# A change to a kernel

A Trainium2 kernel in raw Bass. Each change is traced through the code before it is run; then its result is given, and at the end why.

## The inputs

The reference program's inputs, by name, type and shape:

~~~text
x: float32 [16, 128, 512]
ctx_2048: float32 [16, 128, 512]
mask_Bx1xSxS2_ff0: float32 [16, 1, 128, 128]
L0_xattn_Wq: float32 [512, 512]
L0_xattn_bq: float32 [512]
L0_xattn_Wk: float32 [512, 128]
L0_xattn_bk: float32 [128]
L0_xattn_Wv: float32 [512, 128]
L0_xattn_bv: float32 [128]
L0_xattn_Wo: float32 [512, 512]
L0_xattn_bo: float32 [512]
L0_xattn_gamma: float32 [512]
L0_xattn_beta: float32 [512]
L1_xattn_ln1_scale: float32 [512]
L1_xattn_ln1_offset: float32 [512]
L1_xattn_wq1: float32 [512, 2048]
L1_xattn_bq1: float32 [2048]
L1_xattn_wk1: float32 [512, 2048]
L1_xattn_bk1: float32 [2048]
L1_xattn_wv1: float32 [512, 2048]
L1_xattn_bv1: float32 [2048]
L1_xattn_wo1: float32 [2048, 512]
L1_xattn_bo1: float32 [512]
L1_xattn_bias_k1: float32 [1, 1, 16, 128]
L1_xattn_bias_v1: float32 [1, 1, 16, 128]
L1_xattn_ln2_scale: float32 [512]
L1_xattn_ln2_offset: float32 [512]
L1_xattn_wq2: float32 [512, 2048]
L1_xattn_bq2: float32 [2048]
L1_xattn_wk2: float32 [512, 2048]
L1_xattn_bk2: float32 [2048]
L1_xattn_wv2: float32 [512, 2048]
L1_xattn_bv2: float32 [2048]
L1_xattn_wo2: float32 [2048, 512]
L1_xattn_bo2: float32 [512]
L1_xattn_bias_k2: float32 [1, 1, 16, 128]
L1_xattn_bias_v2: float32 [1, 1, 16, 128]
L1_xattn_ln_mlp_scale: float32 [512]
L1_xattn_ln_mlp_offset: float32 [512]
L1_xattn_w_fc1: float32 [512, 2048]
L1_xattn_b_fc1: float32 [2048]
L1_xattn_w_fc2: float32 [2048, 512]
L1_xattn_b_fc2: float32 [512]
~~~

## The kernel

This version passes the check below. Parts that the changes do not touch are left out, as marked.

~~~python
from contextlib import ExitStack
import concourse.bass as bass
from concourse import mybir
P = 128
F32 = mybir.dt.float32
F32R = mybir.dt.float32r
ALU = mybir.AluOpType
ACT = mybir.ActivationFunctionType
AXX = mybir.AxisListType.X
PASSES = ((0, 0), (0, 1), (1, 0))
D = 512
C = D // P
HALVES = 2
SEQ = 8
TB = 2
BT = SEQ // TB
BTOK = BT * P
# ... lines 18 to 29 left out
PIECES = sum(len(parts) for _, parts in SPLIT_AT.values())
# ... lines 31 to 38 left out
FG = 8
Q_SLABS = G0 + LAYERS * G1 + FG // 2
V_SLABS = 1 + LAYERS * G1 + FG // 2
# ... lines 42 to 48 left out
COLS = COL_MLP_OFF + C
def build(nc, x, xT, cT, mask, wq, wk0, wk, wv0, wv, wo, vec, ident_in, gb_rows, bo_rows, bv_rows, biasv_rows, out):
    ctx = ExitStack()
    with ctx:
# ... lines 53 to 58 left out
        CT = sb("CT", [P, 2, C, SEQ * P], F32R)
        AT = sb("AT", [P, 2, C, SEQ * P], F32R)
        RAWS = [nc.alloc_sbuf_tensor_at(f"raw_{k}", [P, 2, C, SEQ * P], F32, offset=at + i * 8 * C * SEQ * P) for i, k in enumerate("cx")]
# ... lines 62 to 64 left out
        HF = sb("HF", [P, 2, BTOK])
# ... lines 66 to 93 left out
        VP = in_arena("VP", [P, SEQ, KV0, 32], F32, 16384)
        P0D = in_arena("P0D", [P, 1024], F32, 24576)
        Q0 = in_arena("Q0", [P, 2, 2, BTOK], F32R, 28672)
        CX0 = in_arena("CX0", [P, 3, 2, BTOK], F32R, 36864)
        KF = in_arena("KF", [P, TB, BTOK], F32, 36864)
# ... lines 99 to 104 left out
        Q = in_arena("Q", [P, BTOK], F32, 0)
# ... lines 106 to 108 left out
        PT = in_arena("PT", [P, BTOK], F32, 16576)
        CX = in_arena("CX", [P, 2, 2, BTOK], F32R, 18624)
        HB = in_arena("HB", [P, 2, 2, 2, BTOK], F32R, 32768)
        PS = ctx.enter_context(nc.psum_tensor("PS", [P, 8, 512], F32))
        BA, BB, BC, BD, BS, BPT, BPV = 0, 1, 2, 3, 4, 6, 7
        B0 = BC
        BANKS_MLP = (BS, BS + 1, BPT, BPV)
        BANKS_NEXT, BANKS_WARM, BANKS_LAST = (BA, BS, BS + 1, BPT), (BPV, BD, BB, BA), (BA, BB, BS, BS + 1)
        BANKS_FIRST, BANKS_TURN = (BA, BB, BPV, BS), (BA, BC, BD, BB)
        LAST_ROWS = (BS, BA, BS + 1, BPT)
# ... lines 119 to 121 left out
        ld_src = [[sem(f"ld_{k}_{p}") for p in range(2)] for k in ("c0", "x0", "c1", "x1")]
# ... lines 123 to 127 left out
        zeros_done = sem("zeros_done")
# ... lines 129 to 142 left out
        h_ps, gelu_done, h_hi, h_lo, m_ps, madd = (sem(n) for n in ("h_ps", "gelu_done", "h_hi", "h_lo", "m_ps", "madd"))
# ... lines 144 to 147 left out
        def source(i, p, a):
            return (CT, AT)[i % 2][:, a, 2 * p:2 * p + 2, i // 2 * BTOK:(i // 2 + 1) * BTOK]
        def raw_source(i, p):
            return RAWS[i % 2][:, 1, 2 * p:2 * p + 2, i // 2 * BTOK:(i // 2 + 1) * BTOK]
        def down_bank(gp, m, t, tail):
            if tail:
                return BPT + t % 2
            return BC + (t if gp or m >= 2 else t % 2)
# ... lines 156 to 170 left out
        def _(sp):
# ... lines 172 to 191 left out
            def load_half(hf):
# ... lines 193 to 235 left out
                for gp in range(1, FG // 2):
                    load_slabs(gp + LAYERS * G1)
                if more:
# ... lines 239 to 241 left out
                    sp.wait_ge(h_ps, (hf + 1) * FG * TB * 2 - 4)
# ... lines 243 to 248 left out
            def store(hf, tb):
                sp.wait_ge(madd, (hf + 1) * FG * TB * BT - (TB - 1 - tb) * 2 * BT)
# ... lines 251 to 266 left out
            for hf in range(HALVES):
                load_half(hf)
                store(hf, 0)
                if hf + 1 < HALVES:
                    sp.wait_ge(h_ps, (hf + 1) * FG * TB * 2)
# ... lines 272 to 279 left out
        def split(eng, hi_op, n, count, width=1024):
            eng.wait_ge(ld[n], count * 16 + 16)
            take_wait(eng)
            hi_op(W[:, n, 0, 0:width], RAW[:, n, 0:width]).then_inc(w_hi[n], 1)
            eng.wait_ge(w_hi[n], count + 1)
# ... lines 285 to 287 left out
        def _(pool):
            def copy_hi(out, in_):
                return nc.gpsimd.tensor_scalar(out, in_, 1.0, 0.0, ALU.mult, ALU.add)
            def psplit(n, count, width=1024):
                split(nc.gpsimd, copy_hi, n, count, width)
# ... lines 293 to 295 left out
            def clear():
                nc.gpsimd.memset(VP[:], 0.0).then_inc(zeros_done, 1)
# ... lines 298 to 307 left out
            for hf in range(HALVES):
# ... lines 309 to 319 left out
                def pieces(n, parts, s):
                    count = (nv if n in (1, 2) else nq) + (0 if s < 4 else 1 if s < 25 else G0)
                    if parts[0] == 0:
                        pool.wait_ge(ld[n], count * 16 + 16)
# ... lines 324 to 331 left out
                        elif hf:
                            pool.wait_ge(m_ps, hf * FG * TB * BT)
# ... lines 334 to 360 left out
                        norm(s + 1)
                    if s == STEPS0 - 2:
                        sub_rows(0, 0)
                    if s + 3 < STEPS0:
                        sub(s + 3)
                    if s in BO_AT:
                        add_bo_tile(BO_AT[s])
                    if s in SPLIT_AT:
                        n, parts = SPLIT_AT[s]
                        pieces(n, parts, s)
                def weights(n, h):
                    pool.wait_ge(rc_done, n * 2 + (h + 1))
                    nc.gpsimd.tensor_tensor(PR[:, :, 0:P], PR[:, :, 0:P],
                                            RC[:, 0, 0:BT].unsqueeze(2).to_broadcast([P, BT, P]),
                                            ALU.mult).then_inc(norm_done, 1)
                def add_layer_bo(ly, tb):
                    pool.wait_ge(ld_bo, (hf * 4 + ly) * 16 + 32)
                    pool.wait_ge(xn_done, norm_index(hf, ly) * TB + (tb + 1))
                    add_bo(tb)
                for ly in range(LAYERS):
                    b0 = half_units(hf, ly)
                    lq, lv = nq + G0 + ly * G1, nv + 1 + ly * G1
                    def even(g, first=False):
                        n = b0 + g * TB
                        weights(n, 0)
                        if first and ly == 0:
                            pool.wait_ge(o0_ps, (hf + 1) * ROWS0)
                        pool.wait_ge(o_ps, n * BT)
                        psplit(3, lq + g)
                        weights(n, 1)
                        if first and ly == 0:
                            add_layer_bo(0, 0)
                            sub_rows(0, 1)
                            add_layer_bo(0, 1)
                        if first and ly:
                            add_layer_bo(ly, 1)
                    def odd(g):
                        n = b0 + g * TB + 1
                        weights(n, 0)
                        pool.wait_ge(q_ps, n * 2 + 2)
                        psplit(0, lq + g + 1)
                        psplit(2, lv + g + 1)
                        weights(n, 1)
                    even(0, True)
                    odd(0)
                    with pool.Fori(1, G1 - 1, 1) as g:
                        even(g)
                        odd(g)
                    even(G1 - 1)
                    n = b0 + (NB1 - 1)
                    weights(n, 0)
                    if ly + 1 < LAYERS:
                        sub_rows(ly + 1, 0)
                    pool.wait_ge(q_ps, n * 2 + 2)
                    psplit(0, lq + G1)
                    if ly + 1 < LAYERS:
                        psplit(2, lv + G1)
                        weights(n, 1)
                        add_layer_bo(ly + 1, 0)
                        sub_rows(ly + 1, 1)
                    else:
                        weights(n, 1)
                lq, lv = nq + G0 + LAYERS * G1, nv + 1 + LAYERS * G1
                add_layer_bo(LAYERS, 0)
                psplit(2, lv)
                pool.wait_ge(o_ps, half_units(hf, LAYERS) * BT)
                psplit(3, lq)
                add_layer_bo(LAYERS, 1)
                if hf + 1 < HALVES:
                    clear()
        @block.tensor
        def _(pe):
            def triple(out, lhs, rhs, chunks, fresh=None, pieces=None):
                k, total = 0, chunks * len(PASSES)
                for c in range(chunks):
                    if fresh is not None:
                        pe.wait_ge(at_lo, fresh + (c + 1))
                    if pieces is not None and c % 2 == 0:
                        pe.wait_ge(src_lo[pieces[0]], pieces[1] * 2 + (c // 2 + 1))
                    for a, b in PASSES:
# ... lines 441 to 446 stand in the diff
                       lambda c, b: src[:, b, c, tb * BTOK:(tb + 1) * BTOK], C, fresh, pieces).then_inc(done, 1)
            def down(hf, gp, m, first=False, tiles=range(BT), tail=False):
                e, m0 = m % 2, hf * FG * TB + gp * 4
                w = W[:, 2 + e].rearrange("p a (h n) -> p a h n", n=D)
                pe.wait_ge(h_lo, m0 * 2 + (2 * m + 2))
                pe.wait_ge(w_ready[2 + e], (hf * Q_SLABS + G0 if e else hf * V_SLABS + 1) + LAYERS * G1 + gp + 1)
                for t in tiles:
                    if gp == 0 and m == 0 and t < 2:
                        pe.wait_ge(xadd, x_count(hf, half_units(hf, LAYERS)) + (t - 1))
                    elif gp == 0 and m < 2 or gp == 0 and m == 2 and t < 2:
                        pe.wait_ge(madd, m0 * BT + (m * BT + t - 1))
                    elif tail:
                        pe.wait_ge(madd, m0 * BT + (m * BT + t - 1))
                    elif gp or m > 2:
                        pe.wait_ge(madd, m0 * BT + (m * BT + t - 3))
                    triple(PS[:, down_bank(gp, m, t, tail), :], lambda f, a: HB[:, m % 2, f, a, t * P:(t + 1) * P],
                           lambda f, b: w[:, b, f, :], 2).then_inc(m_ps, 1)
            for hf in range(HALVES):
                nq, nv = hf * Q_SLABS, hf * V_SLABS
                u0, s0 = hf * UNITS0, hf * STEPS0
                x0 = hf * (ROWS0 + LAYERS * NB1 * BT)
                def k0(tb):
                    pe.wait_ge(w_ready[1], nv + 1)
                    if tb:
                        pe.wait_ge(vt_ev, (hf + 1) * TB)
                    elif hf:
                        pe.wait_ge(gelu_done, hf * FG * TB * 2)
                    w = W[:, 1, :, 0:C * P].rearrange("p a (c n) -> p a c n", n=P)
                    triple(PS[:, BB, :], lambda c, a: w[:, a, c, :],
                           lambda c, b: CT[:, b, c, tb * BTOK:(tb + 1) * BTOK], C, None, (2 * tb, hf)).then_inc(k0_ps, 1)
                def values0(tb):
                    pe.wait_ge(w_ready[2], nv + 1)
                    if tb:
                        pe.wait_ge(vt_ev, hf * TB + 1)
                    else:
                        pe.wait_ge(k0_hi, hf * TB + 1)
                    w = W[:, 2, :, 0:C * P].rearrange("p a (c n) -> p a c n", n=P)
                    triple(PS[:, BB, :], lambda c, a: w[:, a, c, :],
                           lambda c, b: CT[:, b, c, tb * BTOK:(tb + 1) * BTOK], C, None, (2 * tb, hf)).then_inc(vt_ps, 1)
                def turn0(tb):
                    if hf == 0 and tb == 0:
                        pe.wait_ge(ld_ident, 16)
                    pe.wait_ge(vt_ev, hf * TB + (tb + 1))
                    if tb:
                        pe.wait_ge(v0_ev, hf * TB + 1)
                    else:
                        pe.wait_ge(q0_lo, u0 + 1)
                    for b in range(BT):
                        ins = nc.tensor.transpose(PS[:, BA, b * P:(b + 1) * P], VT[:, tb, b * P:(b + 1) * P], IDENT[:])
                    ins.then_inc(v0_ps, 1)
                def q0(u, rows_done=0):
                    g, tb, j = u // 4, u // 2 % 2, u % 2
                    pe.wait_ge(w_ready[0], nq + (g + 1))
                    if u:
                        pe.wait_ge(q0_lo, u0 + u)
                    elif hf:
                        pe.wait_ge(gelu_done, hf * FG * TB * 2)
                    if u == 1:
                        pe.wait_ge(v0_ev, (hf + 1) * TB)
                    if rows_done:
                        pe.wait_ge(xadd, x0 + rows_done)
                    project(BA, 0, 256, j * P, AT, tb, q0_ps, None, (2 * tb + 1, hf) if j == 0 and u < 4 else None)
                def s0_(s):
                    u, b = s // 4, s % 4
                    pe.wait_ge(q0_lo, u0 + (u + 1))
                    pe.wait_ge(k0_lo, hf * TB + (tile0(s) // BT + 1))
                    if s:
                        pe.wait_ge(z0, s0 + s)
                    elif hf:
                        pe.wait_ge(madd, hf * FG * TB * BT - BT)
                    for k, (a, c) in enumerate(PASSES):
                        for i in range(4):
                            rows = slice(32 * i, 32 * i + 32)
                            ins = nc.tensor.matmul(PS[:, B0 + i, 0:256],
                                                   Q0[rows, u % 2, a, b * P:(b + 1) * P],
                                                   KZ[rows, c, tile0(s), :, :], start=(k == 0), stop=(k == 2))
                    ins.then_inc(s0_ps, 1)
                def t0(s):
                    pe.wait_ge(norm0, s0 + (s + 1))
                    if s:
                        pe.wait_ge(t0_ev, s0 + s)
                    elif hf:
                        pe.wait_ge(madd, hf * FG * TB * BT)
                    for h in range(KV0):
                        ins = nc.tensor.transpose(PS[:, BPT + h // 4, h % 4 * P:(h % 4 + 1) * P],
                                                  P0[s % BUFS0][:, h * P:(h + 1) * P], IDENT[:])
                    ins.then_inc(t0_ps, 1)
                def pv0(s):
                    u, b = s // 4, s % 4
                    pe.wait_ge(t0_ev, s0 + (s + 1))
                    if s == 0:
                        pe.wait_ge(k0_hi, (hf + 1) * TB)
                    elif b == 0:
                        pe.wait_ge(cx0_lo, u0 + u)
                    for e in range(2):
                        for j in range(4):
                            ins = nc.tensor.matmul(PS[32 * j:32 * j + 32, BB, b * P:(b + 1) * P], VP[:, tile0(s), 2 * j + e, :],
                                                   PT0[s % 2][:, (2 * j + e) * P:(2 * j + e + 1) * P],
                                                   start=(e == 0), stop=(e == 1))
                    ins.then_inc(pv0_ps, 1)
                def out0(s):
                    n, t = ROWS_AT[s]
                    pe.wait_ge(cx0_lo, u0 + (2 * n + 2))
                    pe.wait_ge(w_ready[3], nq + (n // 2 + 1))
                    pe.wait_ge(q0_lo, u0 + 2 + sum(k < s for k in Q_AT))
                    if n or t:
                        pe.wait_ge(xadd, x0 + (n * BT + t))
                    w = W[:, 3].rearrange("p a (h n) -> p a h n", n=D)
                    triple(PS[:, BA, :], lambda h, a: CX0[:, (2 * n + h) % 3, a, t * P:(t + 1) * P],
                           lambda h, b: w[:, b, h, :], 2).then_inc(o0_ps, 1)
                def last_rows0(t, h):
                    w = W[:, 3].rearrange("p a (h n) -> p a h n", n=D)
                    for i, (a, b) in enumerate(PASSES):
                        ins = nc.tensor.matmul(PS[:, LAST_ROWS[t], :], CX0[:, h, a, t * P:(t + 1) * P], w[:, b, h, :],
                                               start=(h == 0 and i == 0), stop=(h == 1 and i == len(PASSES) - 1))
                    return ins
                def keys(n, tb, h, slab, bank=BB):
                    pe.wait_ge(k_ev, n * 2 + h)
                    if h == 0:
                        pe.wait_ge(w_ready[1], slab + 1)
                    project(bank, 1, 256, h * P, CT, tb, k_ps)
                def queries(n, tb, h, slab, fresh=None):
                    pe.wait_ge(q_ev, n * 2 + h)
                    if h == 0:
                        pe.wait_ge(w_ready[0], slab + 1)
                    project(BA, 0, 256, h * P, AT, tb, q_ps, fresh)
                def values(n, tb, slab, adds, parts=range(4)):
                    w = W[:, 2].rearrange("p a (c n) -> p a c n", n=256)
                    for p in parts:
                        i, b = p // 2, p % 2
                        if p == 0:
                            pe.wait_ge(w_ready[2], slab + 1)
                        if b == 0 and adds is not None:
                            pe.wait_ge(xadd, x_count(hf, n) + (i + adds))
                        t = (tb * BT + p) * P
                        ins = triple(PS[:, BC + i, b * 256:(b + 1) * 256], lambda c, a: CT[:, a, c, t:t + P],
                                     lambda c, b_: w[:, b_, c, :], C)
                        if b:
                            ins.then_inc(v_ps, 1)
# ... lines 586 to 591 stand in the diff
                s0_(0)
                turn0(0)
                if hf:
                    last_down((0, 1))
                s0_(1)
                values0(1)
                if hf:
                    last_down((2, 3))
                s0_(2)
                turn0(1)
                k0(1)
                q0(1)
                s0_(3)
                n1, w1 = half_units(hf, 0), nv + 1
                for s in range(STEPS0):
                    t0(s)
                    if s:
                        pv0(s - 1)
                    if s + 4 < STEPS0:
                        s0_(s + 4)
                    if s in Q_AT:
                        q0(Q_AT[s], sum(k < s for k in ROWS_AT))
                    if s in ROWS_AT:
                        out0(s)
                    if s == STEPS0 - 4:
                        pe.wait_ge(z0, s0 + STEPS0)
                        keys(n1, 0, 0, w1, BS)
                    if s == STEPS0 - 3:
                        values(n1, 0, w1, None, (0, 1))
                    if s == STEPS0 - 2:
                        values(n1, 0, w1, None, (2, 3))
                    if s == STEPS0 - 1:
                        keys(n1, 0, 1, w1, BS + 1)
                pe.wait_ge(w_ready[3], nq + G0)
                last_rows0(0, 0)
                last_rows0(1, 0)
                pv0(STEPS0 - 1)
                pe.wait_ge(k_ev, n1 * 2 + 2)
                last_rows0(2, 0)
                last_rows0(3, 0)
                pe.wait_ge(cx0_lo, u0 + UNITS0)
                for t in range(BT):
                    last_rows0(t, 1).then_inc(o0_ps, 1)
                def norm_t(i, tb, banks, chunks=range(C)):
                    t = i * TB + tb
                    pe.wait_ge(xn_done, t + 1)
                    for c in chunks:
                        for b in range(BT):
                            ins = nc.tensor.transpose(PS[:, banks[c], b * P:(b + 1) * P],
                                                      XN[:, b, c * P:(c + 1) * P], IDENT[:])
                        ins.then_inc(tr_ps, 1)
                def scores(n, h):
                    pe.wait_ge(q_ev, n * 2 + (h + 1))
                    pe.wait_ge(k_ev, n * 2 + (h + 1))
                    pe.wait_ge(exp_done, n * 2 + h)
                    for b in range(BT):
                        ins = nc.tensor.matmul(PS[:, BS + b // 2, b % 2 * 256:b % 2 * 256 + T1],
                                               Q[:, b * P:(b + 1) * P], K[:, h, b, 0:T1], start=True, stop=True)
                    ins.then_inc(s_ps, 1)
                def transposes(n, h):
                    pe.wait_ge(norm_done, n * 2 + (h + 1))
                    pe.wait_ge(t_ev, n * 2 + h)
                    for b in range(BT):
                        ins = nc.tensor.transpose(PS[:, BPT, b * P:(b + 1) * P], PR[:, b, 0:P], IDENT[:])
                    ins.then_inc(t_ps, 1)
                def weigh(n, tb, h):
                    pe.wait_ge(t_ev, n * 2 + (h + 1))
                    pe.wait_ge(v_ev, n * 2 + 2)
                    pe.wait_ge(cx_lo, n * 2 + h)
                    for b in range(BT):
                        ins = nc.tensor.matmul(PS[:, BPV, b * P:(b + 1) * P], V[:, tb, b, h * P:(h + 1) * P],
                                               PT[:, b * P:(b + 1) * P], start=True, stop=True)
                    ins.then_inc(pv_ps, 1)
                def rows(n, slab):
                    w = W[:, 3].rearrange("p a (h n) -> p a h n", n=D)
                    pe.wait_ge(cx_lo, n * 2 + 2)
                    pe.wait_ge(w_ready[3], slab + 1)
                    for t in range(BT):
                        if t < 2:
                            pe.wait_ge(v_ev, n * 2 + (t + 3))
                        else:
                            pe.wait_ge(xadd, x_count(hf, n) + (t - 1))
                        triple(PS[:, BC + t % 2, :], lambda h, a: CX[:, h, a, t * P:(t + 1) * P],
                               lambda h, b: w[:, b, h, :], 2).then_inc(o_ps, 1)
                def rows_part(t, h):
                    w = W[:, 3].rearrange("p a (h n) -> p a h n", n=D)
                    for i, (a, b) in enumerate(PASSES):
                        ins = nc.tensor.matmul(PS[:, BC + t % 2, :], CX[:, h, a, t * P:(t + 1) * P], w[:, b, h, :],
                                               start=(h == 0 and i == 0), stop=(h == 1 and i == len(PASSES) - 1))
                    return ins
                for ly in range(LAYERS):
                    b0 = half_units(hf, ly)
                    lq, lv = nq + G0 + ly * G1, nv + 1 + ly * G1
                    lk = lv
                    at_now = norm_index(hf, ly) * 8
                    def unit(g, tb):
                        n = b0 + g * TB + tb
                        scores(n, 0)
                        keys(n, tb, 1, lk + g)
                        queries(n, tb, 1, lq + g)
                        transposes(n, 0)
                        rows(n - 1, lq + g - (1 - tb))
                        weigh(n, tb, 0)
                        scores(n, 1)
                        keys(n + 1, 1 - tb, 0, lk + g + tb)
                        queries(n + 1, 1 - tb, 0, lq + g + tb)
                        transposes(n, 1)
                        values(n + 1, 1 - tb, lv + g + tb, -5)
                        weigh(n, tb, 1)
                    def first_unit():
                        for i in range(2):
                            pe.wait_ge(v_ev, b0 * 2 + (i + 1))
                            values(b0 + 1, 1, lv, None, (2 * i, 2 * i + 1))
                        pe.wait_ge(xadd, x_count(hf, b0))
                        norm_t(norm_index(hf, ly), 0, BANKS_FIRST)
                        queries(b0, 0, 0, lq, at_now)
                        scores(b0, 0)
                        queries(b0, 0, 1, lq)
                        keys(b0 + 1, 1, 0, lk)
                        transposes(b0, 0)
                        scores(b0, 1)
# ... lines 713 to 718 stand in the diff
                        weigh(b0, 0, 1)
                    def next_unit():
                        queries(b0, 0, 0, lq, at_now)
                        values(b0 + 1, 1, lv, -5, (0,))
                        scores(b0, 0)
                        queries(b0, 0, 1, lq)
                        pe.wait_ge(q_ev, b0 * 2 + 2)
                        pe.wait_ge(k_ev, b0 * 2 + 2)
                        norm_t(norm_index(hf, ly), 1, BANKS_WARM)
                        transposes(b0, 0)
                        values(b0 + 1, 1, lv, -5, (1,))
                        pe.wait_ge(at_lo, at_now + C + 1)
                        weigh(b0, 0, 0)
                        scores(b0, 1)
                        pe.wait_ge(at_lo, at_now + 2 * C)
                        keys(b0 + 1, 1, 0, lk)
                        queries(b0 + 1, 1, 0, lq)
                        transposes(b0, 1)
                        values(b0 + 1, 1, lv, -5, (2, 3))
                        weigh(b0, 0, 1)
                    def last_unit_to_layer():
                        g, n = G1 - 1, b0 + (NB1 - 1)
                        scores(n, 0)
                        keys(n, 1, 1, lk + g)
                        queries(n, 1, 1, lq + g)
                        transposes(n, 0)
                        rows(n - 1, lq + g)
                        weigh(n, 1, 0)
                        scores(n, 1)
                        keys(n + 1, 0, 0, lk + G1)
                        values(n + 1, 0, lv + G1, -5, (0, 1))
                        transposes(n, 1)
                        pe.wait_ge(t_ev, n * 2 + 2)
                        norm_t(norm_index(hf, ly + 1), 0, BANKS_NEXT)
                        weigh(n, 1, 1)
                        values(n + 1, 0, lv + G1, -5, (2, 3))
                        rows(n, lq + g)
                        keys(n + 1, 0, 1, lk + G1)
                    def last_unit_to_mlp():
                        g, n = G1 - 1, b0 + (NB1 - 1)
                        scores(n, 0)
                        keys(n, 1, 1, lk + g)
                        rows(n - 1, lq + g)
                        queries(n, 1, 1, lq + g)
                        transposes(n, 0)
                        scores(n, 1)
                        weigh(n, 1, 0)
                        norm_t(norm_index(hf, LAYERS), 0, BANKS_LAST, range(2))
                        pe.wait_ge(cx_lo, n * 2 + 1)
                        rows_part(0, 0)
                        rows_part(1, 0)
                        pe.wait_ge(exp_done, n * 2 + 2)
                        norm_t(norm_index(hf, LAYERS), 0, BANKS_LAST, range(2, C))
                        transposes(n, 1)
                        weigh(n, 1, 1)
                    if ly == 0:
                        first_unit()
                    else:
                        next_unit()
                    unit(0, 1)
                    with pe.Fori(1, G1 - 1, 1) as g:
                        unit(g, 0)
                        unit(g, 1)
                    unit(G1 - 1, 0)
                    if ly + 1 < LAYERS:
                        last_unit_to_layer()
                    else:
                        last_unit_to_mlp()
                lq, lv = nq + G0 + LAYERS * G1, nv + 1 + LAYERS * G1
                mlp_now = norm_index(hf, LAYERS) * 8
                def hidden(gp, m, first=False, blocks=range(2)):
                    e, tb, m0 = m % 2, m // 2, hf * FG * TB + gp * 4
                    pe.wait_ge(w_ready[e], (lv if e else lq) + gp + 1)
                    for f in blocks:
                        if m or not first:
                            pe.wait_ge(gelu_done, m0 * 2 + (2 * m + f - 1))
                        fresh = mlp_now + tb * C if first and e == 0 and f == 0 else None
                        project(BA + f, e, 256, f * P, AT, tb, h_ps, fresh)
                def last_rows():
                    n = half_units(hf, LAYERS) - 1
                    pe.wait_ge(cx_lo, n * 2 + 2)
                    for t in range(BT):
                        if t >= 2:
                            pe.wait_ge(xadd, x_count(hf, n) + (t - 1))
                            rows_part(t, 0)
                        rows_part(t, 1).then_inc(o_ps, 1)
                hidden(0, 0, True, (0,))
                last_rows()
                hidden(0, 0, True, (1,))
# ... lines 808 to 813 stand in the diff
                hidden(0, 3, True)
                down(hf, 0, 2, True)
                for gp in range(1, FG // 2):
                    hidden(gp, 0)
                    down(hf, gp - 1, 3)
                    for m in range(1, 4):
                        hidden(gp, m)
                        if hf + 1 == HALVES or gp + 1 < FG // 2 or m < 3:
                            down(hf, gp, m - 1)
            down(HALVES - 1, FG // 2 - 1, 3)
        @block.scalar
        def _(act):
            act.wait_ge(ld_vec, 16)
            nc.scalar.activation(BQS[:].rearrange("p (l h) -> p l h", l=LAYERS),
                                 VEC[:, COL_LAYER:LAYERS_END].rearrange("p (l n) -> p l n", l=LAYERS)[:, :, COL_BQ:COL_BQ + H1],
                                 ACT.Copy, scale=K1 ** -0.5).then_inc(const_done, 1)
            for e in range(2):
                nc.scalar.activation(BKM[:, e:e + 1], VEC[:, COL_BK0:COL_BK0 + 1], ACT.Copy,
                                     scale=VEC[:, COL_EVEN + e:COL_EVEN + e + 1]).then_inc(const_done, 1)
            act.wait_ge(const_done, 3)
            def warm(func):
                nc.scalar.activation(WARM[:], VEC[:, COL_EVEN:COL_EVEN + 1], func)
            def whi(n, count, done, width=1024):
                act.wait_ge(ld[n], count * 16 + 16)
                act.wait_ge(*done)
                take_wait(act)
                nc.scalar.activation(W[:, n, 0, 0:width], RAW[:, n, 0:width], ACT.Copy).then_inc(w_hi[n], 1)
            def high(hf, i):
                for p in range(2):
                    act.wait_ge(ld_src[i][p], hf * 16 + 16)
                    nc.scalar.activation(source(i, p, 0), raw_source(i, p), ACT.Copy).then_inc(src_hi[i], 1)
            for hf in range(HALVES):
                u0, s0 = hf * UNITS0, hf * STEPS0
                def kev0(tb):
                    act.wait_ge(k0_ps, hf * TB + (tb + 1))
                    nc.scalar.activation(KF[:, tb, :], PS[:, BB, :], ACT.Identity, bias=VEC[:, COL_BK0:COL_BK0 + 1])
                    for e in range(2):
                        ins = nc.scalar.activation(KZ[:, 0, tb * BT:(tb + 1) * BT, e, :], PS[:, BB, :].rearrange("p (b t) -> p b t", t=P),
                                                   ACT.Identity, bias=BKM[:, e:e + 1], scale=VEC[:, COL_EVEN + e:COL_EVEN + e + 1])
                    ins.then_inc(k0_hi, 1)
                def vtev0(tb):
                    act.wait_ge(vt_ps, hf * TB + (tb + 1))
                    nc.scalar.activation(VT[:, tb, :], PS[:, BB, :], ACT.Copy).then_inc(vt_ev, 1)
                def qev0(u):
                    act.wait_ge(q0_ps, u0 + (u + 1))
                    jj = jj0(u)
                    nc.scalar.activation(Q0[:, u % 2, 0, :], PS[:, BA, :], ACT.Identity, bias=VEC[:, COL_BQ0 + jj:COL_BQ0 + jj + 1]).then_inc(q0_hi, 1)
                def vev0(tb):
                    if tb == 0:
                        act.wait_ge(zeros_done, hf + 1)
                    act.wait_ge(v0_ps, hf * TB + (tb + 1))
                    for e in range(2):
                        ins = nc.scalar.activation(
                            VP[:, tb * BT:(tb + 1) * BT, :, :].rearrange("p b (j f) d -> p b j f d", f=2)[:, :, :, e, e * HD0:(e + 1) * HD0],
                            PS[:, BA, :].rearrange("p (b j f d) -> p b j f d", b=BT, f=2, d=HD0)[:, :, :, e, :], ACT.Copy)
                    ins.then_inc(v0_ev, 1)
                def e0(s):
                    act.wait_ge(max0, s0 + (s + 1))
                    if s >= 2:
                        act.wait_ge(rc0, s0 + (s - 1))
                    for h in range(OWN):
                        nc.scalar.activation(P0[s % BUFS0][:, h * P:(h + 1) * P], P0[s % BUFS0][:, h * P:(h + 1) * P], ACT.Exp,
                                             bias=MX[:, s % BUFS0, h:h + 1], accum_out=SUM0[:, s % 2, h:h + 1])
                    act.wait_ge(sub0, s0 + (s + 1))
                    nc.scalar.activation(P0[s % BUFS0][:, OWN * P:KV0 * P], P0[s % BUFS0][:, OWN * P:KV0 * P], ACT.Exp).then_inc(exp0, 1)
                def cxhi0(u):
                    act.wait_ge(pv0_ps, s0 + (u * 4 + 4))
                    if u == 0:
                        act.wait_ge(k0_lo, (hf + 1) * TB)
                    if u >= 3:
                        act.wait_ge(o0_ps, hf * ROWS0 + (u - 1) // 2 * 4)
                    nc.scalar.activation(CX0[:, u % 3, 0, :], PS[:, BB, :], ACT.Identity,
                                         bias=VEC[:, COL_BV0:COL_BV0 + 1]).then_inc(cx0_hi, 1)
                def root(r):
                    act.wait_ge(ln_step, r * 6 + 2)
                    take_wait(act)
                    nc.scalar.activation(SD[:], NT[:], ACT.Sqrt, scale=-2.0).then_inc(sd_done, 1)
                def first_keys(h, bank):
                    act.wait_ge(k_ps, half_units(hf, 0) * 2 + (h + 1))
                    nc.scalar.activation(K[:, h, :, P:T1], VEC[:, COL_LAYER + COL_BIASK + h:COL_LAYER + COL_BIASK + h + 1].unsqueeze(1).to_broadcast([P, BT, 1]), ACT.Copy)
                    nc.scalar.activation(K[:, h, :, 0:P], PS[:, bank, :].rearrange("p (b t) -> p b t", t=P), ACT.Identity,
# ... lines 895 to 902 left out
                else:
                    whi(1, hf * V_SLABS, (h_ps, hf * FG * TB * 2), 512)
                    warm(ACT.Exp)
                    high(hf, 3)
                    whi(2, hf * V_SLABS, (m_ps, hf * FG * TB * BT - BT), 512)
# ... lines 908 to 918 left out
                for s in range(STEPS0):
# ... lines 920 to 922 left out
                    nc.scalar.activation(PT0[s % 2].rearrange("p (a n) -> p a n", a=2), PS[:, BPT:BPT + 2, :],
# ... lines 924 to 935 left out
                def norm_high(ly, tb, banks, chunks=range(C)):
                    t, cols = norm_index(hf, ly) * TB + tb, layer_cols(ly)
                    for c in chunks:
                        act.wait_ge(tr_ps, t * C + (c + 1))
                        for dst, done in ((AT[:, 0, c, tb * BTOK:(tb + 1) * BTOK], at_hi), (PS[:, banks[c], :], f_done)):
                            nc.scalar.activation(dst, PS[:, banks[c], :], ACT.Identity, bias=VEC[:, cols + COL_OFF + c:cols + COL_OFF + c + 1],
                                                 scale=VEC[:, cols + COL_SCALE + c:cols + COL_SCALE + c + 1]).then_inc(done, 1)
                for ly in range(LAYERS):
                    b0 = half_units(hf, ly)
                    cols = layer_cols(ly)
                    def qev(n, h, head, ly=ly):
                        act.wait_ge(q_ps, n * 2 + (h + 1))
                        take_wait(act)
                        nc.scalar.activation(Q[:], PS[:, BA, :], ACT.Identity,
# ... lines 950 to 956 left out
                    def turned(n, h):
                        act.wait_ge(t_ps, n * 2 + (h + 1))
                        nc.scalar.activation(PT[:], PS[:, BPT, :], ACT.Copy).then_inc(t_ev, 1)
# ... lines 960 to 974 left out
                    def first_unit():
                        norm_high(ly, 0, BANKS_FIRST, range(1))
                        root(hf * 8 + 2)
                        norm_high(ly, 0, BANKS_FIRST, range(1, C))
# ... lines 979 to 989 left out
                        norm_high(ly, 1, BANKS_TURN, range(1, C))
                        qev(b0 + 1, 0, 0)
                        cx_high(b0, 0, 1)
                    def next_unit():
# ... lines 994 to 1000 left out
                        norm_high(ly, 1, BANKS_WARM, range(1, C))
# ... lines 1002 to 1006 left out
                    def last_unit_to_layer():
# ... lines 1008 to 1017 left out
                        norm_high(ly + 1, 0, BANKS_NEXT, range(2, C))
                    def last_unit_to_mlp():
# ... lines 1020 to 1032 left out
                        norm_high(LAYERS, 0, BANKS_LAST, range(3, C))
# ... lines 1034 to 1046 left out
                def gelus(gp, first, last=False):
                    m0 = hf * FG * TB + gp * 4
                    lq, lv = hf * Q_SLABS + G0 + LAYERS * G1, hf * V_SLABS + 1 + LAYERS * G1
                    for m in range(4):
                        for f in range(2):
# ... lines 1052 to 1055 left out
                            nc.scalar.activation(HF[:, f, :], PS[:, BA + f, :], ACT.Gelu,
                                                 bias=VEC[:, bass.ds(gp * 4 + (COL_FC1 + m % 2 * 2 + f), 1)]).then_inc(gelu_done, 1)
# ... lines 1058 to 1072 left out
                for gp in range(1, FG // 2 - 1):
                    gelus(gp, False)
                gelus(FG // 2 - 1, False, True)
        @block.vector
        def _(dve):
            V_ = nc.vector
            dve.wait_ge(const_done, 3)
            def vsplit(n, count, width=1024):
                split(V_, V_.tensor_copy, n, count, width)
            def wlo(n, count, width=1024):
                dve.wait_ge(w_hi[n], count + 1)
# ... lines 1084 to 1091 left out
            def add_rows(bank, tile, filled, count, done):
                dve.wait_ge(filled, count)
                V_.tensor_tensor(X[:, tile, :], PS[:, bank, :], X[:, tile, :], ALU.add).then_inc(done, 1)
            def madd_(hf, gp, m, first=False, tiles=range(BT), tail=False):
                m0 = hf * FG * TB + gp * 4
# ... lines 1097 to 1100 left out
            for hf in range(HALVES):
# ... lines 1102 to 1111 left out
                def qlo0(u):
                    jj = jj0(u)
                    dve.wait_ge(q0_hi, u0 + (u + 1))
                    V_.scalar_tensor_tensor(Q0[:, u % 2, 1, :], PS[:, BA, :], VEC[:, COL_BQ0 + jj:COL_BQ0 + jj + 1],
# ... lines 1116 to 1140 left out
                def add0(n, t, bank):
                    add_rows(bank, n % 2 * BT + t, o0_ps, o0 + (n * BT + t + 1), xadd)
# ... lines 1143 to 1186 left out
                def lows(i, tb, banks, chunks=range(C)):
                    t = i * TB + tb
                    for c in chunks:
                        dve.wait_ge(f_done, t * C + (c + 1))
                        V_.tensor_tensor(AT[:, 1, c, tb * BTOK:(tb + 1) * BTOK], PS[:, banks[c], :],
                                         AT[:, 0, c, tb * BTOK:(tb + 1) * BTOK].bitcast(F32), ALU.subtract).then_inc(at_lo, 1)
                last_down = lambda tiles: madd_(hf - 1, FG // 2 - 1, 3, False, tiles, True)
# ... lines 1194 to 1199 left out
                else:
                    wlo(1, nk, 512)
                    madd_(hf - 1, FG // 2 - 1, 2)
# ... lines 1203 to 1218 left out
                for s in range(STEPS0):
# ... lines 1220 to 1227 left out
                    if s - 1 in ROWS_AT:
# ... lines 1229 to 1231 left out
                        add0(n, t, BA)
# ... lines 1233 to 1239 left out
                def first_values(parts=range(2)):
                    for i in parts:
                        dve.wait_ge(v_ps, n1 * 2 + (i + 1))
                        dve.wait_ge(vb_done, hf * LAYERS * 2 + 1)
                        V_.tensor_tensor(V[:, 0, 2 * i:2 * i + 2, :], PS[:, BC + i, :].rearrange("p (b d) -> p b d", d=256),
# ... lines 1245 to 1259 left out
                for c in range(1, C):
                    own(1, 0, (c - 1,))
                    lows(i1, 0, BANKS_FIRST, (c,))
                own(1, 0, (C - 1,))
# ... lines 1264 to 1271 left out
                def add_block(n, tb, measured=False):
                    for t in range(BT):
                        add_rows(BC + t % 2, tb * BT + t, o_ps, n * BT + (t + 1), xadd)
                        if measured:
                            stats(tb, (t,), x_count(hf, n) + (t + 1))
                for ly in range(LAYERS):
# ... lines 1278 to 1286 left out
                    def vev(n, tb, g, parts=range(2), rows_ready=None):
                        for i in parts:
# ... lines 1289 to 1291 left out
                            V_.tensor_tensor(V[:, tb, 2 * i:2 * i + 2, :], PS[:, BC + i, :].rearrange("p (b d) -> p b d", d=256),
# ... lines 1293 to 1313 left out
                    def first_unit():
# ... lines 1315 to 1324 left out
                        dve.wait_ge(tr_ps, (i1 * TB + 1) * C)
# ... lines 1326 to 1330 left out
                    def next_unit():
# ... lines 1332 to 1335 left out
                        dve.wait_ge(tr_ps, (i * TB + 1) * C)
# ... lines 1337 to 1343 left out
                        lows(i, 1, BANKS_WARM, range(3, C))
# ... lines 1345 to 1349 left out
                    def last_unit_to_layer():
# ... lines 1351 to 1361 left out
                        dve.wait_ge(tr_ps, i * TB * C)
# ... lines 1363 to 1367 left out
                        lows(i, 0, BANKS_NEXT, range(2, C))
                        vev(n + 1, 0, 0, (1,))
                    def last_unit_to_mlp():
# ... lines 1371 to 1376 left out
                        dve.wait_ge(tr_ps, i * TB * C)
# ... lines 1378 to 1384 left out
                        lows(i, 0, BANKS_LAST, range(3, C))
# ... lines 1386 to 1399 left out
                def hsplit(gp, m):
                    m0 = hf * FG * TB + gp * 4
                    for f in range(2):
                        dve.wait_ge(gelu_done, m0 * 2 + (2 * m + f + 1))
# ... lines 1404 to 1407 left out
                def first_pair():
                    n, i = half_units(hf, LAYERS) - 1, norm_index(hf, LAYERS)
                    for t in range(BT):
                        add_rows(BC + t % 2, BT + t, o_ps, n * BT + (t + 1), xadd)
# ... lines 1412 to 1417 left out
                    dve.wait_ge(tr_ps, (i * TB + 1) * C)
# ... lines 1419 to 1425 left out
                    lows(i, 1, BANKS_MLP, range(2, C))
# ... lines 1427 to 1451 left out
                for gp in range(1, FG // 2 - 1):
                    pair(gp)
                pair(FG // 2 - 1, True)
            madd_(HALVES - 1, FG // 2 - 1, 3)
# ... lines 1456 to 1460 left out
def _layout(np, a):
    halves = lambda x: x.reshape(HALVES, TB, BT, P, C, P).transpose(0, 1, 5, 4, 2, 3).reshape(HALVES, TB, P, C, BTOK)
# ... lines 1463 to 1471 left out
    for i in (1, 2):
        cols += [per(a[f"L1_xattn_{n}{i}"]) for n in ("bq", "bk", "bias_k", "bias_v")]
        cols += [per(a[f"L1_xattn_ln{i}_{n}"]) for n in ("scale", "offset")]
    cols += [np.zeros((P, COL_SCALE), np.float32), per(a["L1_xattn_ln_mlp_scale"]), per(a["L1_xattn_ln_mlp_offset"])]
# ... lines 1476 to 1508 left out
~~~

## The check

Each version is built for the chip and then run in the instruction-level simulator with its race detector on. The run must end, and the outputs must be finite and agree with the reference within bounds. A version can fail by a data race, a semaphore race, a deadlock, NaN or inf, wrong values, a read of memory that it has not written, or a refusal by the build. The simulator fills memory that was never written with NaN and refuses most reads of bytes that still belong to an earlier tile.

## Change 1, to the kernel above

~~~diff
--- before.py
+++ after.py
@@ -441,6 +441,14 @@
                         ins = nc.tensor.matmul(out, lhs(c, a), rhs(c, b), start=(k == 0), stop=(k == total - 1))
                         k += 1
                 return ins
+            def fill(bank, count):
+                for k in range(count):
+                    nc.tensor.matmul(PS[:, bank, :], CT[:, 0, k % C, 0:P], CT[:, 0, k % C, 0:BTOK], start=True, stop=True)
+            def fill_first(bank, count):
+                pe.wait_ge(zeros_done, 1)
+                zeros = VP[:, 0:2].rearrange("p a h d -> p (a h d)")
+                for _ in range(count):
+                    nc.tensor.matmul(PS[:, bank, :], zeros[:, 0:P], zeros, start=True, stop=True)
             def project(bank, kind, width, col, src, tb, done, fresh=None, pieces=None):
                 w = W[:, kind].rearrange("p a (c n) -> p a c n", n=width)
                 triple(PS[:, bank, :], lambda c, a: w[:, a, c, col:col + P],
@@ -586,6 +594,8 @@
                 last_down = lambda tiles: down(hf - 1, FG // 2 - 1, 3, False, tiles, True)
                 if hf:
                     down(hf - 1, FG // 2 - 1, 2)
+                else:
+                    fill_first(BPT, 6)
                 k0(0)
                 q0(0)
                 values0(0)
@@ -713,6 +723,7 @@
                         weigh(b0, 0, 0)
                         pe.wait_ge(v_ev, b0 * 2 + 4)
                         pe.wait_ge(k_ev, b0 * 2 + 3)
+                        fill(BA, 16)
                         norm_t(norm_index(hf, ly), 1, BANKS_TURN)
                         transposes(b0, 1)
                         queries(b0 + 1, 1, 0, lq, at_now + 4)
@@ -808,6 +819,8 @@
                 hidden(0, 1, True)
                 down(hf, 0, 0, True, range(2))
                 norm_t(norm_index(hf, LAYERS), 1, BANKS_MLP)
+                pe.wait_ge(gelu_done, hf * FG * TB * 2 + 4)
+                fill(BA, 14)
                 down(hf, 0, 0, True, range(2, BT))
                 down(hf, 0, 1, True)
                 hidden(0, 2, True)
~~~

### Trace

1. The hunks, in order.
 - Hunk 1 defines `fill(bank, count)`: F32R matmuls from `CT[:, 0, k % C, ...]` into one whole PSUM bank. It also defines `fill_first(bank, count)`, which waits `zeros_done >= 1` and runs matmuls on `VP[:, 0:2]` viewed flat.
 - Hunk 2 calls `fill_first(BPT, 6)`, bank 6, only for hf 0, before `k0(0)`.
 - Hunk 3 calls `fill(BA, 16)`, bank 0, in `first_unit` (ly 0 of each half), before `norm_t(..., 1, BANKS_TURN)`.
 - Hunk 4 adds a wait on `gelu_done` and `fill(BA, 14)` in the MLP, after `norm_t(..., 1, BANKS_MLP)`. No semaphore is incremented by any new instruction.

2. Shapes and legality. `VP` is `[P, SEQ, KV0, 32]` F32 at arena byte 16384, and `P0D` follows at 24576. Those 8192 bytes are 2048 floats, and 8 * KV0 * 32 = 2048 gives KV0 = 8. `VP[:, 0:2]` is therefore 2 * 8 * 32 = 512 contiguous columns. The operands are `zeros[:, 0:P]` [128,128] and `zeros` [128,512], with an output of 512 fp32, exactly one bank. `fill` has lhsT [128,128], rhs [128,512] with BTOK = 512, both F32R. The Trainium skill's TensorE page gives a moving limit of 128x512 for all dtypes. Each matmul has `start=True, stop=True`, so no group stays open. These are legal.

3. Is `VP` written before `fill_first` reads it? The only increment printed is `nc.gpsimd.memset(VP[:], 0.0).then_inc(zeros_done, 1)`, covering the whole tensor. The wait for 1 is met by its completion. The same value is used by `vev0` in hf 0: `act.wait_ge(zeros_done, hf + 1)`. The second `clear()` comes at the end of hf 0's Pool stream, behind waits such as `o_ps` that PE raises much later, so no second increment can compete with this wait.

4. Can `zeros_done` depend on PE work behind the new wait? `clear` is called at the end of the Pool loop only `if hf + 1 < HALVES`, so hf 0's clear has to be elsewhere, in the omitted lines after its definition. Its exact neighbours are not printed. The printed Pool helper `psplit` waits on loads and its own `w_hi`, and calls an omitted `take_wait`. Nothing printed puts a PE wait ahead of it, so no cycle is visible. A small doubt remains.

5. Is `VP` overwritten while `fill_first` still reads it? The next writer is ACT in `vev0(0)`, behind `act.wait_ge(v0_ps, ...)`. `v0_ps` is raised by the last transpose of `turn0(0)`, issued on PE after all six fills. The TensorE page states that matmuls start and complete in program order, so the increment covers the reads. Closed.

6. Bank 6 at hf 0. No PE instruction precedes the fill in the half. The next printed writer is `t0(0)`, on PE. Its reader, ACT's `PT0` copy from `PS[:, BPT:BPT + 2, :]`, consumes transposes that overwrite the four 128-column blocks of bank 6. The bank is completely rewritten, so zeros never reach a result.

7. `fill(BA, 16)`: is bank 0 still being read? Before it PE issues `queries(b0, 0, 1, lq)` into BA, then `scores(b0, 1)`, whose first line is `pe.wait_ge(q_ev, n * 2 + (h + 1))`, here `b0 * 2 + 2`. `q_ev` counts evictions of BA by `nc.scalar.activation(Q[:], PS[:, BA, :], ...)`. The increment itself is on an omitted line, but `queries` uses the same count to reuse BA.

8. Could the wait inside `norm_t` (`xn_done`) have been what protected BA? It sits after the fill, so the question matters. Earlier BA readers include DVE `lows(i1, 0, BANKS_FIRST, ...)` for chunk 0 and the last-row add from `LAST_ROWS[1] = BA`. The first is covered by `queries(b0, 0, 0, lq, at_now)`, which waits `at_lo` through `at_now + 4`. The second is covered by `pe.wait_ge(xadd, x_count(hf, b0))` at the head of `first_unit`. Both queries already wrote BA after those. Closed by the `q_ev` wait in `scores(b0, 1)`.

9. After the 16 fills, `norm_t` writes BA with four transposes of 128 columns, covering all 512. Readers wait `tr_ps`, which only the transposes raise. These PE writes land in program order. No partial sum is open in BA, so the cleared `has_written` bits harm nothing.

10. `CT` contents for `fill`. Index 0 is the high half, columns 0:512 are tb 0, and chunks 0 to 3 are k % 4. `high(hf, 0)` writes it through `source(0, p, 0)`, and `k0(0)` on PE has waited `src_lo[0]` for both chunk pairs. `CT` is therefore written and finite at both fill sites.

11. In hf 0's MLP, can the next half's load overwrite what `fill(BA, 14)` reads? If `RAWS` overlays `CT`, loads go to `RAWS[...][:, 1, ...]`, the low part, while the fill reads part 0. Part 0 changes only through ACT's `high(hf + 1, 0)`. The printed load order places an `if more:` after the slabs of gp 1 to 3. Any ACT step after a later `h_ps` wait is ordered behind this fill, since `hidden(0, 2)` follows on PE. The exact lines are omitted, and nothing printed shows an earlier conversion.

12. `fill(BA, 14)`: BA state. FG * TB * 2 = 32, so the base is 0 or 32. `hidden(0, 0)` and `hidden(0, 1)` produce four blocks, alternating BA and BB. Each gelu reads `PS[:, BA + f, :]` and raises `gelu_done` by 1. Base + 4 means both reads of BA have finished, so there is no bank conflict. `hidden(0, 2)` next waits base + 3 and base + 4, and starts afresh.

13. Does the new wait deadlock? Gelu 3 and 4 need `h_ps` of `hidden(0, 1)`, already issued, and `HF` free from m = 0. `down(hf, 0, 0, True, range(2))` already waited `h_lo >= m0 * 2 + 2`, so m = 0 has been split. If ACT does the tb 1 `norm_high` first, its `tr_ps` comes from `norm_t` issued before the wait. That normalisation's statistics are finished, because `norm_t` waited `xn_done`. No printed ACT line ahead of gelu 4 needs `m_ps` of tiles 2 and 3. Originally `down(hf, 0, 1)` needed `h_lo` of m = 1, hence the same four gelus, so the wait only moves earlier past two tiles of `down(0, 0)`.

14. Banks around the second fill: `down` tiles 0 and 1 sit in BC and BD, `BANKS_MLP` is (4, 5, 6, 7). Neither includes bank 0.

15. Weighing. All three fills write banks that are drained and later fully rewritten, read written data, and raise nothing. The riskiest access is `fill(BA, 16)` ahead of `xn_done`, closed by `q_ev >= b0 * 2 + 2` in `scores(b0, 1)`. The remaining doubts are omitted lines: Pool's first `clear` and ACT's order around gelu 4. The forecast is a pass.

Verdict before the run: it passes the check (chance of passing: 92 in 100).

### Result

The version passed the check. It also gave the right result on a Trainium2 chip.

## Why change 1 passed

A near version failed with a data race:

~~~text
PsumBankConflict: PSUM bank conflict (core 0): DVE READ(PS) and the earlier PE WRITE(PS) both use PSUM bank 2, partitions 0-31, and nothing orders them: the earlier instruction is PE instruction #5933 and engine DVE is only synchronized with PE instructions through #5908.
Prior Instruction I-5363 :  PE Matmult out=[dt.float32@PS_set+1024:[[4096, 128], [1, 512]]] in=[dt.float32r@CT_set+2048:[[8192, 128], [1, 512]], dt.float32r@CT_set+2048:[[8192, 128], [1, 128]]] start_tensor_calc=True stop_tensor_calc=True tile_size=(128, 128) tile_position=(0, 0) 
[cut]
~~~

From that version to this one:

~~~diff
--- before.py
+++ after.py
@@ -820,5 +820,6 @@
                 down(hf, 0, 0, True, range(2))
                 norm_t(norm_index(hf, LAYERS), 1, BANKS_MLP)
-                fill(BC, 14)
+                pe.wait_ge(gelu_done, hf * FG * TB * 2 + 4)
+                fill(BA, 14)
                 down(hf, 0, 0, True, range(2, BT))
                 down(hf, 0, 1, True)
~~~

The place most easily broken is the MLP fill: a whole-bank PE write dropped between `down(hf, 0, 0, True, range(2))` and the later tiles. The near version wrote `fill(BC, 14)` there. `down_bank` returns `BC + (t if gp or m >= 2 else t % 2)`, so for gp 0, m 0 the tiles 0 and 1 lie in banks 2 and 3, and DVE reads them afterwards. PE wrote bank 2 again without waiting for that reader. The message names the pair's engines and bank: "DVE READ(PS) and the earlier PE WRITE(PS) both use PSUM bank 2", with a prior matmul whose operands are `CT_set`, as in `fill`. The DVE instruction is cut; the reader is most likely the add of `down` tile 0. PE waits `xadd` for the earlier row adds in `down` itself, before the fill, and #5933 lies 25 after #5908, which fits six matmuls of tile 1, sixteen transposes and three fills (`CT_set+2048` is chunk 2, so k = 2).

This version moves the fill to BA, bank 0, whose recent readers are ACT's gelus, `PS[:, BA + f, :]`, each raising `gelu_done`. The wait for `hf * FG * TB * 2 + 4` covers all four gelus of `hidden(0, 0)` and `hidden(0, 1)`. The next BA writer is PE itself in `hidden(0, 2, True)`. The rule comes from the message and the Trainium skill's PSUM page: two engines on one bank and quadrant must be ordered.

The trace in hindsight. The forecast was right; step 12 decided it, with the `gelu_done` count, and step 14 noted that BC and BD hold the `down` tiles. Step 12 recounts correctly: `hidden(0, 2)` next waits base + 3 and base + 4 (2 * 2 + 0 - 1 = 3, then 4). Steps 4, 7, 11 and 13 rested partly on left-out lines: the first `clear`, the `q_ev` increment, the ACT and load order late in the half. The pass settles these for the simulator, and the chip run gave the right result.

To carry over. When dummy matmuls are added to keep PE busy, check for each target bank which engine last reads it and that PE has waited for that read's count; a bank just filled by a real product still awaits its reader.
